# A change to a kernel

A Trainium2 kernel in Tile for eight cores. Each change is traced through the code before it is run; then its result is given, and at the end why.

## The inputs

From the reference program:

~~~python
kernel_name = 'mk_xattn_ffn_d1_seqx_r8_118266'
~~~

The reference program's inputs, by name, type and shape, before any split over the cores:

~~~text
x: bfloat16 [4, 512, 128]
ctx_1024: bfloat16 [4, 77, 128]
L0_xattn_Wq: bfloat16 [1024, 128]
L0_xattn_Wk: bfloat16 [1024, 128]
L0_xattn_Wv: bfloat16 [1024, 128]
L0_xattn_Wo: bfloat16 [128, 1024]
L0_xattn_bo: bfloat16 [128]
L0_ffn_W_router: bfloat16 [128, 8]
L0_ffn_b_router: bfloat16 [8]
L0_ffn_W1: bfloat16 [8, 128, 512]
L0_ffn_b1: bfloat16 [8, 512]
L0_ffn_W2: bfloat16 [8, 512, 128]
L0_ffn_b2: bfloat16 [8, 128]
~~~

## The kernel

This version passes the check below.

~~~python
import concourse.tile as tile
import concourse.bass as bass
from concourse import mybir
from concourse.masks import make_identity
BF = mybir.dt.bfloat16
F32 = mybir.dt.float32
U32 = mybir.dt.uint32
ALU = mybir.AluOpType
ACTF = mybir.ActivationFunctionType
H, DH, NK, E, FC = 16, 64, 77, 8, 4
ROWS = H * NK
NM = (ROWS + 127) // 128
HG = [(0, 6), (6, 5), (11, 5)]
SLOTS = []
for _m in range(NM):
    for _h in range(_m * 128 // NK, (min(ROWS, _m * 128 + 128) - 1) // NK + 1):
        SLOTS.append((_m, _h))
NS = len(SLOTS)
def input_shard_spec():
    return {
        "x": (("core_a", "core_b"), "hbm", None),
        "ctx_1024": (("core_a", "core_b"), None, None),
    }
def kernel(tc, ins, outs):
    nc = tc.nc
    out = outs[0]
    with (
        tc.sbuf_pool(name="sb", bufs=1) as sb,
        tc.sbuf_pool(name="wk", bufs=2) as wk,
        tc.sbuf_pool(name="ff", bufs=3) as ff,
        tc.psum_pool(name="ps", bufs=8) as pp,
    ):
        def ps32():
            return pp.tile([128, 512], F32, name="ps")
        def ps16():
            return pp.tile([128, 1024], BF, name="ps")
        x_sb = sb.tile([128, 2, 128], BF, name="x_sb")
        wk_sb = sb.tile([128, 4, 2, 128], BF, name="wk_sb")
        wq_sb = sb.tile([128, 4, 2, 128], BF, name="wq_sb")
        wv_sb = sb.tile([128, 4, 2, 128], BF, name="wv_sb")
        wo_sb = sb.tile([128, 1024], BF, name="wo_sb")
        ctx_sb = sb.tile([NK, 128], BF, name="ctx_sb")
        wr_sb = sb.tile([128, 8], BF, name="wr_sb")
        bo_sb = sb.tile([1, 128], BF, name="bo_sb")
        boT = sb.tile([128, 1], BF, name="boT")
        br_sb = sb.tile([1, 8], BF, name="br_sb")
        b1_sb = sb.tile([8, 512], BF, name="b1_sb")
        b2_sb = sb.tile([1, E, 128], BF, name="b2_sb")
        w1_sb = sb.tile([128, E, 512], BF, name="w1_sb")
        w2_sb = sb.tile([128, E, 4, 128], BF, name="w2_sb")
        def wview(k):
            return ins[k][:, :].rearrange("(g p k) c -> p g k c", g=4, p=128)
        nc.sync.dma_start(out=x_sb[:], in_=ins["x"][0, :, :].rearrange("(p t) d -> p t d", p=128))
        nc.scalar.dma_start(out=ctx_sb[:], in_=ins["ctx_1024"][0, :, :])
        nc.sync.dma_start(out=wk_sb[:], in_=wview("L0_xattn_Wk"))
        nc.sync.dma_start(out=wq_sb[:], in_=wview("L0_xattn_Wq"))
        nc.sync.dma_start(out=wv_sb[:], in_=wview("L0_xattn_Wv"))
        nc.sync.dma_start(out=wo_sb[:], in_=ins["L0_xattn_Wo"][:, :])
        nc.gpsimd.dma_start(out=wr_sb[:], in_=ins["L0_ffn_W_router"][:, :])
        nc.gpsimd.dma_start(out=b1_sb[:], in_=ins["L0_ffn_b1"][:, :])
        nc.gpsimd.dma_start(out=boT[:], in_=ins["L0_xattn_bo"][:].unsqueeze(1))
        nc.gpsimd.dma_start(out=bo_sb[:], in_=ins["L0_xattn_bo"][:].unsqueeze(0))
        nc.gpsimd.dma_start(out=br_sb[:], in_=ins["L0_ffn_b_router"][:].unsqueeze(0))
        nc.gpsimd.dma_start(out=b2_sb[:], in_=ins["L0_ffn_b2"][:, :].unsqueeze(0))
        for e0, e1 in ((0, 2), (2, 4), (4, 8)):
            nc.sync.dma_start(out=w1_sb[:, e0:e1, :], in_=ins["L0_ffn_W1"][e0:e1, :, :].rearrange("e d f -> d e f"))
            nc.sync.dma_start(out=w2_sb[:, e0:e1, :, :], in_=ins["L0_ffn_W2"][e0:e1, :, :].rearrange("e (p c) d -> p e c d", p=128))
        nc.scalar.preload_act_table_set("natural_log_exp_and_others")
        ident = sb.tile([128, 128], BF, name="ident")
        make_identity(nc, ident[:])
        ones = sb.tile([128, 128], BF, name="ones")
        nc.vector.memset(ones[:], 1.0)
        eps = sb.tile([128, 1], F32, name="eps")
        nc.vector.memset(eps[:], 1e-5)
        zc = sb.tile([128, 128 + NK + 128], BF, name="zc")
        nc.vector.memset(zc[:], 0.0)
        v_blk = sb.tile([128, NS, DH + 1], BF, name="v_blk")
        sel = sb.tile([128, NM, H], BF, name="sel")
        nc.gpsimd.memset(sel[:], 1.0)
        for cop, base, mul in ((ALU.is_ge, 0, 1), (ALU.is_ge, NK - 1, -1)):
            nc.gpsimd.affine_select(out=sel[:], in_=sel[:], compare_op=cop, fill=0.0, base=base,
                                    pattern=[[mul * 128, NM], [-mul * NK, H]], channel_multiplier=mul)
        s0 = 0
        for m in range(NM):
            n = sum(1 for a, _ in SLOTS if a == m)
            h0 = SLOTS[s0][1]
            nc.gpsimd.tensor_copy(out=v_blk[:, s0 : s0 + n, DH], in_=sel[:, m, h0 : h0 + n])
            s0 += n
        iota8 = sb.tile([128, E], F32, name="iota8")
        for e in range(E):
            nc.gpsimd.memset(iota8[:, e : e + 1], float(e))
        def ln_stats(src):
            st = wk.tile([128, 6], F32, name="st")
            nc.vector.bn_stats(out=st[:], in_=src)
            mv = wk.tile([128, 2], F32, name="mv")
            nc.vector.bn_aggr(out=mv[:], in_=st[:])
            lnv = wk.tile([128, 1], F32, name="lnv")
            rs = wk.tile([128, 1], F32, name="rs")
            nc.scalar.activation(out=lnv[:], in_=mv[:, 1:2], func=ACTF.Ln, bias=eps[:])
            nc.scalar.activation(out=rs[:], in_=lnv[:], func=ACTF.Exp, scale=-0.5)
            return mv, rs
        xnT = sb.tile([128, 2, 128], BF, name="xnT")
        xrT = sb.tile([128, 2, 128], BF, name="xrT")
        pxn, pxr = ps16(), ps16()
        for t in range(2):
            mv, rs = ln_stats(x_sb[:, t, :])
            xn = wk.tile([128, 128], BF, name="xn")
            nc.vector.tensor_scalar(out=xn[:], in0=x_sb[:, t, :], scalar1=mv[:, 0:1], scalar2=rs[:], op0=ALU.subtract, op1=ALU.mult)
            nc.tensor.transpose(out=pxn[:, t * 128 : (t + 1) * 128], in_=xn[:], identity=ident[:])
            nc.tensor.transpose(out=pxr[:, t * 128 : (t + 1) * 128], in_=x_sb[:, t, :], identity=ident[:])
        nc.vector.tensor_copy(out=xnT[:].rearrange("p t i -> p (t i)"), in_=pxn[:, :256])
        nc.scalar.copy(out=xrT[:].rearrange("p t i -> p (t i)"), in_=pxr[:, :256])
        ps = ps16()
        nc.tensor.transpose(out=ps[:, :NK], in_=ctx_sb[:], identity=ident[:NK, :NK])
        nc.vector.tensor_copy(out=zc[:, 128 : 128 + NK], in_=ps[:, :NK])
        ctxT = zc[:, 128 : 128 + NK]
        wkT = sb.tile([128, 1024], BF, name="wkT")
        ps = ps16()
        for i in range(8):
            nc.tensor.transpose(out=ps[:, i * 128 : (i + 1) * 128], in_=wk_sb[:, i // 2, i % 2, :], identity=ident[:])
        nc.vector.tensor_copy(out=wkT[:, :512], in_=ps[:, :512])
        nc.scalar.copy(out=wkT[:, 512:], in_=ps[:, 512:])
        kT = sb.tile([128, 4, 2, NK], BF, name="kT")
        for hf in range(2):
            ps = ps32()
            for i in range(4):
                nc.tensor.matmul(ps[:, i * NK : (i + 1) * NK], lhsT=wkT[:, (hf * 4 + i) * 128 : (hf * 4 + i + 1) * 128], rhs=ctxT, start=True, stop=True)
            dst = kT[:, hf * 2 : hf * 2 + 2].rearrange("p g k j -> p (g k j)")
            if hf == 0:
                nc.vector.tensor_copy(out=dst, in_=ps[:, : 4 * NK])
            else:
                nc.scalar.copy(out=dst, in_=ps[:, : 4 * NK])
        kp = sb.tile([128, ROWS], BF, name="kp")
        bank = [ps32() for _ in range(4)]
        for g in range(4):
            for k in range(2):
                for q in range(4):
                    p = slice(32 * q, 32 * q + 32)
                    nc.tensor.matmul(bank[q][:, g * NK : (g + 1) * NK], lhsT=wq_sb[p, g, k, :], rhs=kT[p, g, k, :], start=(k == 0), stop=(k == 1), tile_position=(32 * q, 0))
        for q in range(4):
            dst = kp[:, q * 4 * NK : (q + 1) * 4 * NK]
            if q % 2 == 0:
                nc.vector.tensor_copy(out=dst, in_=bank[q][:, : 4 * NK])
            else:
                nc.scalar.copy(out=dst, in_=bank[q][:, : 4 * NK])
        wvT = sb.tile([128, 1024], BF, name="wvT")
        ps = ps16()
        for i in range(8):
            nc.tensor.transpose(out=ps[:, i * 128 : (i + 1) * 128], in_=wv_sb[:, i // 2, i % 2, :], identity=ident[:])
        nc.vector.tensor_copy(
            out=wvT[:].rearrange("c (q i r) -> c i q r", q=4, i=8),
            in_=ps[:].rearrange("c (i q r) -> c i q r", q=4, i=8),
        )
        for b0 in range(0, NS, 8):
            n = min(8, NS - b0)
            ps = ps32()
            for i in range(n):
                m, h = SLOTS[b0 + i]
                off = 128 + m * 128 - NK * h
                nc.tensor.matmul(ps[:, i * 64 : (i + 1) * 64], lhsT=zc[:, off : off + 128], rhs=wvT[:, h * 64 : (h + 1) * 64], start=True, stop=True)
            src = ps[:, : n * 64].rearrange("p (s d) -> p s d", s=n)
            if b0 % 16 == 0:
                nc.vector.tensor_copy(out=v_blk[:, b0 : b0 + n, 0:DH], in_=src)
            else:
                nc.scalar.copy(out=v_blk[:, b0 : b0 + n, 0:DH], in_=src)
        woX = sb.tile([128, 8, 136], BF, name="woX")
        wov = wo_sb[:].rearrange("o (g q r k) -> o q g k r", g=4, q=4, r=32)
        wop = sb.tile([128, 8, 128], BF, name="wop")
        for q in range(4):
            for g in range(2):
                nc.gpsimd.tensor_copy(
                    out=wop[:, 2 * q + g, :].rearrange("o (g k r) -> o g k r", g=2, k=2),
                    in_=wov[:, q, 2 * g : 2 * g + 2],
                )
        ps = ps16()
        pg = ps32()
        for a in range(8):
            nc.tensor.transpose(out=ps[:, a * 128 : (a + 1) * 128], in_=wop[:, a, :], identity=ident[:])
            nc.tensor.matmul(pg[:, a * 8 : (a + 1) * 8], lhsT=wop[:, a, :], rhs=wr_sb[:], start=True, stop=True)
        nc.vector.tensor_copy(out=woX[:, :, 0:128], in_=ps[:].rearrange("p (a o) -> p a o", a=8))
        nc.vector.tensor_copy(out=woX[:, :, 128:136], in_=pg[:, :64].rearrange("p (a o) -> p a o", a=8))
        b1T = sb.tile([128, 4, E], F32, name="b1T")
        ps = ps16()
        b1v = b1_sb[:].rearrange("e (p c) -> e c p", c=4)
        for c in range(4):
            nc.tensor.transpose(out=ps[:, c * 8 : (c + 1) * 8], in_=b1v[:, c, :], identity=ident[:8, :8])
        nc.vector.tensor_copy(out=b1T[:].rearrange("p c e -> p (c e)"), in_=ps[:, :32])
        boB = sb.tile([128, 128], BF, name="boB")
        nc.gpsimd.tensor_copy(out=boB[:], in_=boT[:].broadcast_to([128, 128]))
        ncs = sb.tile([128, E], F32, name="ncs")
        brb = sb.tile([128, E], F32, name="brb")
        ps = ps32()
        nc.tensor.matmul(ps[:, 0:8], lhsT=ones[:], rhs=wr_sb[:], start=True, stop=True)
        nc.tensor.matmul(ps[:, 8:16], lhsT=ones[0:1, :], rhs=br_sb[:], start=True, stop=True)
        nc.scalar.mul(out=ncs[:], in_=ps[:, 0:8], mul=-1.0)
        nc.scalar.copy(out=brb[:], in_=ps[:, 8:16])
        x2 = sb.tile([128, 2, 128], F32, name="x2")
        ynT = sb.tile([128, 2, 128], BF, name="ynT")
        wgt = sb.tile([128, 2, E], F32, name="wgt")
        ets = []
        for t in range(2):
            et = sb.tile([128, NM, 128], BF, name=f"et{t}")
            for m0 in range(0, NM, 4):
                n = min(4, NM - m0)
                ps = ps32()
                for i in range(n):
                    r = min(128, ROWS - (m0 + i) * 128)
                    nc.tensor.matmul(ps[:r, i * 128 : (i + 1) * 128], lhsT=kp[:, (m0 + i) * 128 : (m0 + i) * 128 + r], rhs=xnT[:, t, :], start=True, stop=True)
                nf = n if (m0 + n) * 128 <= ROWS else n - 1
                nc.scalar.activation(out=et[:, m0 : m0 + nf, :].rearrange("j m i -> j (m i)"), in_=ps[:, : nf * 128], func=ACTF.Exp, scale=DH ** -0.5)
                if nf < n:
                    r = ROWS - (NM - 1) * 128
                    nc.scalar.activation(out=et[:r, NM - 1, :], in_=ps[:r, nf * 128 : n * 128], func=ACTF.Exp, scale=DH ** -0.5)
            ets.append(et)
        for t in range(2):
            et = ets[t]
            ob = wk.tile([128, H, DH], BF, name="ob")
            for h0, n in HG:
                ps = ps32()
                idx = [s for s, (m, h) in enumerate(SLOTS) if h0 <= h < h0 + n]
                runs = []
                for s in idx:
                    if runs and SLOTS[runs[-1][0]][0] == SLOTS[s][0]:
                        runs[-1][1] += 1
                    else:
                        runs.append([s, 1])
                for j, (s, c) in enumerate(runs):
                    m, h = SLOTS[s]
                    r = min(128, ROWS - m * 128)
                    nc.tensor.matmul(ps[:, (h - h0) * 65 : (h - h0 + c) * 65], lhsT=et[:r, m, :], rhs=v_blk[:r, s : s + c, :].rearrange("p s d -> p (s d)"), start=(j == 0), stop=(j == len(runs) - 1), skip_group_check=True)
                pv3 = ps[:, : n * 65].rearrange("p (h d) -> p h d", h=n)
                rc = wk.tile([128, 6, 1], F32, name="rc")
                nc.vector.reciprocal(out=rc[:, :n, :], in_=pv3[:, :, 64:65])
                nc.vector.tensor_tensor(out=ob[:, h0 : h0 + n, :], in0=pv3[:, :, 0:64], in1=rc[:, :n, :].broadcast_to([128, n, 64]), op=ALU.mult)
            obf = ob[:].rearrange("p h d -> p (h d)")
            pt = ps16()
            for g in range(8):
                nc.tensor.transpose(out=pt[:, g * 128 : (g + 1) * 128], in_=obf[:, g * 128 : (g + 1) * 128], identity=ident[:])
            oT = wk.tile([128, 1024], BF, name="oT")
            nc.scalar.copy(out=oT[:, :512], in_=pt[:, :512])
            nc.vector.tensor_copy(out=oT[:, 512:], in_=pt[:, 512:])
            pa = ps32()
            nc.tensor.matmul(pa[:, 0:128], lhsT=ones[0:1, :], rhs=bo_sb[:], start=True, stop=False, skip_group_check=True)
            nc.tensor.matmul(pa[:, 128:136], lhsT=boB[:], rhs=wr_sb[:], start=False, stop=False, skip_group_check=True)
            nc.tensor.matmul(pa[:, 0:128], lhsT=ident[:], rhs=x_sb[:, t, :], start=False, stop=False, skip_group_check=True)
            nc.tensor.matmul(pa[:, 128:136], lhsT=xrT[:, t, :], rhs=wr_sb[:], start=False, stop=False, skip_group_check=True)
            for g in range(8):
                nc.tensor.matmul(pa[:, 0:136], lhsT=oT[:, g * 128 : (g + 1) * 128], rhs=woX[:, g, :], start=False, stop=(g == 7), skip_group_check=True)
            mv, rs = ln_stats(pa[:, 0:128])
            yn = wk.tile([128, 128], BF, name="yn")
            nc.vector.tensor_scalar(out=yn[:], in0=pa[:, 0:128], scalar1=mv[:, 0:1], scalar2=rs[:], op0=ALU.subtract, op1=ALU.mult)
            py = ps16()
            nc.tensor.transpose(out=py[:, 0:128], in_=yn[:], identity=ident[:])
            nc.vector.tensor_copy(out=ynT[:, t, :], in_=py[:, 0:128])
            lg0 = wk.tile([128, E], F32, name="lg0")
            nc.vector.scalar_tensor_tensor(out=lg0[:], in0=ncs[:], scalar=mv[:, 0:1], in1=pa[:, 128:136], op0=ALU.mult, op1=ALU.add)
            lg = wk.tile([128, E], F32, name="lg")
            nc.vector.scalar_tensor_tensor(out=lg[:], in0=lg0[:], scalar=rs[:], in1=brb[:], op0=ALU.mult, op1=ALU.add)
            nc.scalar.copy(out=x2[:, t, :], in_=pa[:, 0:128])
            m8 = wk.tile([128, 8], F32, name="m8")
            nc.vector.max(out=m8[:], in_=lg[:])
            ix = wk.tile([128, 8], U32, name="ix")
            nc.vector.max_index(out=ix[:], in_max=m8[:], in_values=lg[:])
            dl = wk.tile([128, 1], F32, name="dl")
            nc.gpsimd.tensor_tensor(out=dl[:], in0=m8[:, 1:2], in1=m8[:, 0:1], op=ALU.subtract)
            ex = wk.tile([128, 1], F32, name="ex")
            nc.scalar.activation(out=ex[:], in_=dl[:], func=ACTF.Exp)
            ixf = wk.tile([128, 2], F32, name="ixf")
            nc.gpsimd.tensor_copy(out=ixf[:], in_=ix[:, 0:2])
            w01 = wk.tile([128, 2], F32, name="w01")
            den = wk.tile([128, 1], F32, name="den")
            nc.gpsimd.tensor_scalar(out=den[:], in0=ex[:], scalar1=1.0, scalar2=None, op0=ALU.add)
            nc.vector.reciprocal(out=w01[:, 0:1], in_=den[:])
            nc.gpsimd.tensor_tensor(out=w01[:, 1:2], in0=w01[:, 0:1], in1=ex[:], op=ALU.mult)
            wa = wk.tile([128, 2, E], F32, name="wa")
            for k in range(2):
                nc.gpsimd.tensor_scalar(out=wa[:, k, :], in0=iota8[:], scalar1=ixf[:, k : k + 1], scalar2=w01[:, k : k + 1], op0=ALU.is_equal, op1=ALU.mult)
            nc.gpsimd.tensor_tensor(out=wgt[:, t, :], in0=wa[:, 0, :], in1=wa[:, 1, :], op=ALU.add)
        ynT_f = ynT[:].rearrange("c t i -> c (t i)")
        res = sb.tile([128, 2, 128], BF, name="res")
        acc = x2
        for e in range(E):
            hT = ff.tile([128, 4, 256], BF, name="hT")
            w1v = w1_sb[:, e, :].rearrange("d (p c) -> d c p", c=4)
            for hf in range(2):
                ph = ps32()
                for i in range(2):
                    nc.tensor.matmul(ph[:, i * 256 : (i + 1) * 256], lhsT=w1v[:, hf * 2 + i, :], rhs=ynT_f, start=True, stop=True)
                for i in range(2):
                    c = hf * 2 + i
                    if (e * 4 + c) % 8 in (1, 4, 6):
                        nc.vector.tensor_scalar(out=hT[:, c, :], in0=ph[:, i * 256 : (i + 1) * 256], scalar1=b1T[:, c, e : e + 1], scalar2=0.0, op0=ALU.add, op1=ALU.max)
                    else:
                        nc.scalar.activation(out=hT[:, c, :], in_=ph[:, i * 256 : (i + 1) * 256], func=ACTF.Relu, bias=b1T[:, c, e : e + 1])
            py = ps32()
            for t in range(2):
                o = py[:, t * 128 : (t + 1) * 128]
                nc.tensor.matmul(o, lhsT=ones[0:1, :], rhs=b2_sb[:, e, :], start=True, stop=False)
                for c in range(FC):
                    nc.tensor.matmul(o, lhsT=hT[:, c, t * 128 : (t + 1) * 128], rhs=w2_sb[:, e, c, :], start=False, stop=(c == FC - 1))
            if e < E - 1:
                yw = ff.tile([128, 2, 128], F32, name="yw")
                nc.vector.tensor_tensor(out=yw[:], in0=py[:, :256].rearrange("p (t d) -> p t d", t=2), in1=wgt[:, :, e : e + 1].broadcast_to([128, 2, 128]), op=ALU.mult)
                acc2 = ff.tile([128, 2, 128], F32, name="acc")
                nc.gpsimd.tensor_tensor(out=acc2[:], in0=acc[:], in1=yw[:], op=ALU.add)
                acc = acc2
            else:
                for t in range(2):
                    nc.vector.scalar_tensor_tensor(out=res[:, t, :], in0=py[:, t * 128 : (t + 1) * 128], scalar=wgt[:, t, e : e + 1], in1=acc[:, t, :], op0=ALU.mult, op1=ALU.add)
        every = sb.tile([128, 8, 256], BF, name="every")
        with tc.collective(replica_groups=[list(range(8))], shared_outs=[every[:]], sems=1) as cc:
            (recv,) = cc.sems
            inc = cc.remote_dma_broadcast_einops(every[:], res[:].rearrange("p t d -> p (t d)"), remote_sem=recv, repeat="R p f -> S p R f")
            cc.wait_inc(recv, inc, acquire=[every[:]])
        nc.sync.dma_start(
            out=out[:, :, :].flatten().rearrange("(r p f) -> p r f", r=8, p=128),
            in_=every[:],
        )
~~~

## The check

Each version is built for the chip and then run in the instruction-level simulator with its race detector on. The run must end, and the outputs must be finite and agree with the reference within bounds. A version can fail by a data race, a semaphore race, a deadlock, NaN or inf, wrong values, a read of memory that it has not written, or a refusal by the build. The simulator fills memory that was never written with NaN and refuses most reads of bytes that still belong to an earlier tile. Tile gives a tile its slot at its first write; tiles of one tag take their slots in the order in which the code first writes them, while other ready work may be reordered; a deadlock over slots is found when the kernel is built.

## Change 1, to the kernel above

~~~diff
--- before.py
+++ after.py
@@ -24,16 +24,27 @@
 def kernel(tc, ins, outs):
     nc = tc.nc
     out = outs[0]
+    PE, ACT, DVE = mybir.EngineType.PE, mybir.EngineType.Activation, mybir.EngineType.DVE
     with (
         tc.sbuf_pool(name="sb", bufs=1) as sb,
         tc.sbuf_pool(name="wk", bufs=2) as wk,
-        tc.sbuf_pool(name="ff", bufs=3) as ff,
-        tc.psum_pool(name="ps", bufs=8) as pp,
+        tc.sbuf_pool(name="ff", bufs=4) as ff,
+        tc.psum_pool(name="ps", bufs=7) as pp,
+        tc.psum_pool(name="pw", bufs=1) as pwm,
+        tc.manual_schedule(engines={PE, ACT, DVE}),
     ):
         def ps32():
             return pp.tile([128, 512], F32, name="ps")
         def ps16():
             return pp.tile([128, 1024], BF, name="ps")
+        ones = sb.tile([128, 128], BF, name="ones")
+        nc.vector.memset(ones[:], 1.0)
+        wsrc = sb.tile([128, 512], BF, name="wsrc")
+        nc.vector.memset(wsrc[:], 0.0)
+        wps = pwm.tile([128, 512], F32, name="wps")
+        def warm(n, cols=512):
+            for _ in range(n):
+                nc.tensor.matmul(wps[:, :cols], lhsT=ones[:], rhs=wsrc[:, :cols], start=True, stop=True)
         x_sb = sb.tile([128, 2, 128], BF, name="x_sb")
         wk_sb = sb.tile([128, 4, 2, 128], BF, name="wk_sb")
         wq_sb = sb.tile([128, 4, 2, 128], BF, name="wq_sb")
@@ -41,45 +52,49 @@
         wo_sb = sb.tile([128, 1024], BF, name="wo_sb")
         ctx_sb = sb.tile([NK, 128], BF, name="ctx_sb")
         wr_sb = sb.tile([128, 8], BF, name="wr_sb")
-        bo_sb = sb.tile([1, 128], BF, name="bo_sb")
+        boP = sb.tile([128, 128], BF, name="boP")
         boT = sb.tile([128, 1], BF, name="boT")
-        br_sb = sb.tile([1, 8], BF, name="br_sb")
+        brP = sb.tile([128, 8], BF, name="brP")
         b1_sb = sb.tile([8, 512], BF, name="b1_sb")
-        b2_sb = sb.tile([1, E, 128], BF, name="b2_sb")
+        b2P = sb.tile([128, 128], BF, name="b2P")
         w1_sb = sb.tile([128, E, 512], BF, name="w1_sb")
         w2_sb = sb.tile([128, E, 4, 128], BF, name="w2_sb")
+        ident = sb.tile([128, 128], BF, name="ident")
+        make_identity(nc, ident[:])
         def wview(k):
             return ins[k][:, :].rearrange("(g p k) c -> p g k c", g=4, p=128)
         nc.sync.dma_start(out=x_sb[:], in_=ins["x"][0, :, :].rearrange("(p t) d -> p t d", p=128))
         nc.scalar.dma_start(out=ctx_sb[:], in_=ins["ctx_1024"][0, :, :])
+        nc.scalar.preload_act_table_set("natural_log_exp_and_others")
         nc.sync.dma_start(out=wk_sb[:], in_=wview("L0_xattn_Wk"))
         nc.sync.dma_start(out=wq_sb[:], in_=wview("L0_xattn_Wq"))
         nc.sync.dma_start(out=wv_sb[:], in_=wview("L0_xattn_Wv"))
         nc.sync.dma_start(out=wo_sb[:], in_=ins["L0_xattn_Wo"][:, :])
-        nc.gpsimd.dma_start(out=wr_sb[:], in_=ins["L0_ffn_W_router"][:, :])
-        nc.gpsimd.dma_start(out=b1_sb[:], in_=ins["L0_ffn_b1"][:, :])
-        nc.gpsimd.dma_start(out=boT[:], in_=ins["L0_xattn_bo"][:].unsqueeze(1))
-        nc.gpsimd.dma_start(out=bo_sb[:], in_=ins["L0_xattn_bo"][:].unsqueeze(0))
-        nc.gpsimd.dma_start(out=br_sb[:], in_=ins["L0_ffn_b_router"][:].unsqueeze(0))
-        nc.gpsimd.dma_start(out=b2_sb[:], in_=ins["L0_ffn_b2"][:, :].unsqueeze(0))
+        nc.sync.dma_start(out=wr_sb[:], in_=ins["L0_ffn_W_router"][:, :])
         for e0, e1 in ((0, 2), (2, 4), (4, 8)):
             nc.sync.dma_start(out=w1_sb[:, e0:e1, :], in_=ins["L0_ffn_W1"][e0:e1, :, :].rearrange("e d f -> d e f"))
             nc.sync.dma_start(out=w2_sb[:, e0:e1, :, :], in_=ins["L0_ffn_W2"][e0:e1, :, :].rearrange("e (p c) d -> p e c d", p=128))
-        nc.scalar.preload_act_table_set("natural_log_exp_and_others")
-        ident = sb.tile([128, 128], BF, name="ident")
-        make_identity(nc, ident[:])
-        ones = sb.tile([128, 128], BF, name="ones")
-        nc.vector.memset(ones[:], 1.0)
         eps = sb.tile([128, 1], F32, name="eps")
         nc.vector.memset(eps[:], 1e-5)
         zc = sb.tile([128, 128 + NK + 128], BF, name="zc")
         nc.vector.memset(zc[:], 0.0)
+        nc.vector.memset(boP[:], 0.0)
+        nc.vector.memset(brP[:], 0.0)
+        nc.vector.memset(b2P[:], 0.0)
+        wgb = [sb.tile([128, 128], BF, name=f"wgb{t}") for t in range(2)]
+        for t in range(2):
+            nc.vector.memset(wgb[t][:], 0.0)
         v_blk = sb.tile([128, NS, DH + 1], BF, name="v_blk")
         sel = sb.tile([128, NM, H], BF, name="sel")
         nc.gpsimd.memset(sel[:], 1.0)
         for cop, base, mul in ((ALU.is_ge, 0, 1), (ALU.is_ge, NK - 1, -1)):
             nc.gpsimd.affine_select(out=sel[:], in_=sel[:], compare_op=cop, fill=0.0, base=base,
                                     pattern=[[mul * 128, NM], [-mul * NK, H]], channel_multiplier=mul)
+        nc.gpsimd.dma_start(out=boT[:], in_=ins["L0_xattn_bo"][:].unsqueeze(1))
+        nc.gpsimd.dma_start(out=b1_sb[:], in_=ins["L0_ffn_b1"][:, :])
+        nc.gpsimd.dma_start(out=boP[0:1, :], in_=ins["L0_xattn_bo"][:].unsqueeze(0))
+        nc.gpsimd.dma_start(out=brP[0:1, :], in_=ins["L0_ffn_b_router"][:].unsqueeze(0))
+        nc.gpsimd.dma_start(out=b2P[0:8, :], in_=ins["L0_ffn_b2"][:, :])
         s0 = 0
         for m in range(NM):
             n = sum(1 for a, _ in SLOTS if a == m)
@@ -89,47 +104,63 @@
         iota8 = sb.tile([128, E], F32, name="iota8")
         for e in range(E):
             nc.gpsimd.memset(iota8[:, e : e + 1], float(e))
-        def ln_stats(src):
+        boB = sb.tile([128, 128], BF, name="boB")
+        nc.gpsimd.tensor_copy(out=boB[:], in_=boT[:].broadcast_to([128, 128]))
+        def evac(eng, out, in_):
+            if eng is ACT:
+                nc.scalar.copy(out=out, in_=in_)
+            else:
+                nc.vector.tensor_copy(out=out, in_=in_)
+        def rstd(mv):
+            lnv = wk.tile([128, 1], F32, name="lnv")
+            rs = wk.tile([128, 1], F32, name="rs")
+            nc.scalar.activation(out=lnv[:], in_=mv[:, 1:2], func=ACTF.Ln, bias=eps[:])
+            nc.scalar.activation(out=rs[:], in_=lnv[:], func=ACTF.Exp, scale=-0.5)
+            return rs
+        def stats(src):
             st = wk.tile([128, 6], F32, name="st")
             nc.vector.bn_stats(out=st[:], in_=src)
             mv = wk.tile([128, 2], F32, name="mv")
             nc.vector.bn_aggr(out=mv[:], in_=st[:])
-            lnv = wk.tile([128, 1], F32, name="lnv")
-            rs = wk.tile([128, 1], F32, name="rs")
-            nc.scalar.activation(out=lnv[:], in_=mv[:, 1:2], func=ACTF.Ln, bias=eps[:])
-            nc.scalar.activation(out=rs[:], in_=lnv[:], func=ACTF.Exp, scale=-0.5)
-            return mv, rs
+            return mv
+        warm(6)
         xnT = sb.tile([128, 2, 128], BF, name="xnT")
         xrT = sb.tile([128, 2, 128], BF, name="xrT")
-        pxn, pxr = ps16(), ps16()
-        for t in range(2):
-            mv, rs = ln_stats(x_sb[:, t, :])
-            xn = wk.tile([128, 128], BF, name="xn")
-            nc.vector.tensor_scalar(out=xn[:], in0=x_sb[:, t, :], scalar1=mv[:, 0:1], scalar2=rs[:], op0=ALU.subtract, op1=ALU.mult)
-            nc.tensor.transpose(out=pxn[:, t * 128 : (t + 1) * 128], in_=xn[:], identity=ident[:])
+        xn = sb.tile([128, 2, 128], BF, name="xn")
+        mvs = [stats(x_sb[:, t, :]) for t in range(2)]
+        rss = [rstd(mvs[t]) for t in range(2)]
+        pc = ps16()
+        nc.tensor.transpose(out=pc[:, :NK], in_=ctx_sb[:], identity=ident[:NK, :NK])
+        nc.vector.tensor_copy(out=zc[:, 128 : 128 + NK], in_=pc[:, :NK])
+        ctxT = zc[:, 128 : 128 + NK]
+        pxr = ps16()
+        for t in range(2):
             nc.tensor.transpose(out=pxr[:, t * 128 : (t + 1) * 128], in_=x_sb[:, t, :], identity=ident[:])
+        for t in range(2):
+            nc.vector.tensor_scalar(out=xn[:, t, :], in0=x_sb[:, t, :], scalar1=mvs[t][:, 0:1], scalar2=rss[t][:], op0=ALU.subtract, op1=ALU.mult)
+        nc.scalar.copy(out=xrT[:].rearrange("p t i -> p (t i)"), in_=pxr[:, :256])
+        warm(2)
+        wkT = sb.tile([128, 1024], BF, name="wkT")
+        pk = [ps16(), ps16()]
+        for i in range(8):
+            nc.tensor.transpose(out=pk[i // 4][:, i % 4 * 128 : (i % 4 + 1) * 128], in_=wk_sb[:, i // 2, i % 2, :], identity=ident[:])
+        pxn = ps16()
+        for t in range(2):
+            nc.tensor.transpose(out=pxn[:, t * 128 : (t + 1) * 128], in_=xn[:, t, :], identity=ident[:])
+        evac(DVE, wkT[:, :512], pk[0][:, :512])
+        evac(ACT, wkT[:, 512:], pk[1][:, :512])
         nc.vector.tensor_copy(out=xnT[:].rearrange("p t i -> p (t i)"), in_=pxn[:, :256])
-        nc.scalar.copy(out=xrT[:].rearrange("p t i -> p (t i)"), in_=pxr[:, :256])
-        ps = ps16()
-        nc.tensor.transpose(out=ps[:, :NK], in_=ctx_sb[:], identity=ident[:NK, :NK])
-        nc.vector.tensor_copy(out=zc[:, 128 : 128 + NK], in_=ps[:, :NK])
-        ctxT = zc[:, 128 : 128 + NK]
-        wkT = sb.tile([128, 1024], BF, name="wkT")
-        ps = ps16()
-        for i in range(8):
-            nc.tensor.transpose(out=ps[:, i * 128 : (i + 1) * 128], in_=wk_sb[:, i // 2, i % 2, :], identity=ident[:])
-        nc.vector.tensor_copy(out=wkT[:, :512], in_=ps[:, :512])
-        nc.scalar.copy(out=wkT[:, 512:], in_=ps[:, 512:])
+        warm(2)
         kT = sb.tile([128, 4, 2, NK], BF, name="kT")
         for hf in range(2):
             ps = ps32()
             for i in range(4):
                 nc.tensor.matmul(ps[:, i * NK : (i + 1) * NK], lhsT=wkT[:, (hf * 4 + i) * 128 : (hf * 4 + i + 1) * 128], rhs=ctxT, start=True, stop=True)
-            dst = kT[:, hf * 2 : hf * 2 + 2].rearrange("p g k j -> p (g k j)")
-            if hf == 0:
-                nc.vector.tensor_copy(out=dst, in_=ps[:, : 4 * NK])
-            else:
-                nc.scalar.copy(out=dst, in_=ps[:, : 4 * NK])
+            evac((DVE, ACT)[hf], kT[:, hf * 2 : hf * 2 + 2].rearrange("p g k j -> p (g k j)"), ps[:, : 4 * NK])
+        wvT = sb.tile([128, 1024], BF, name="wvT")
+        pvt = ps16()
+        for i in range(8):
+            nc.tensor.transpose(out=pvt[:, i * 128 : (i + 1) * 128], in_=wv_sb[:, i // 2, i % 2, :], identity=ident[:])
         kp = sb.tile([128, ROWS], BF, name="kp")
         bank = [ps32() for _ in range(4)]
         for g in range(4):
@@ -138,135 +169,133 @@
                     p = slice(32 * q, 32 * q + 32)
                     nc.tensor.matmul(bank[q][:, g * NK : (g + 1) * NK], lhsT=wq_sb[p, g, k, :], rhs=kT[p, g, k, :], start=(k == 0), stop=(k == 1), tile_position=(32 * q, 0))
         for q in range(4):
-            dst = kp[:, q * 4 * NK : (q + 1) * 4 * NK]
-            if q % 2 == 0:
-                nc.vector.tensor_copy(out=dst, in_=bank[q][:, : 4 * NK])
-            else:
-                nc.scalar.copy(out=dst, in_=bank[q][:, : 4 * NK])
-        wvT = sb.tile([128, 1024], BF, name="wvT")
-        ps = ps16()
-        for i in range(8):
-            nc.tensor.transpose(out=ps[:, i * 128 : (i + 1) * 128], in_=wv_sb[:, i // 2, i % 2, :], identity=ident[:])
+            evac((DVE, ACT, DVE, ACT)[q], kp[:, q * 4 * NK : (q + 1) * 4 * NK], bank[q][:, : 4 * NK])
         nc.vector.tensor_copy(
             out=wvT[:].rearrange("c (q i r) -> c i q r", q=4, i=8),
-            in_=ps[:].rearrange("c (i q r) -> c i q r", q=4, i=8),
+            in_=pvt[:].rearrange("c (i q r) -> c i q r", q=4, i=8),
         )
-        for b0 in range(0, NS, 8):
+        warm(2)
+        ets = [sb.tile([128, NM, 128], BF, name=f"et{t}") for t in range(2)]
+        def scores(t, m0):
+            n = min(4, NM - m0)
+            ps = ps32()
+            for i in range(n):
+                r = min(128, ROWS - (m0 + i) * 128)
+                nc.tensor.matmul(ps[:r, i * 128 : (i + 1) * 128], lhsT=kp[:, (m0 + i) * 128 : (m0 + i) * 128 + r], rhs=xnT[:, t, :], start=True, stop=True)
+            nf = n if (m0 + n) * 128 <= ROWS else n - 1
+            nc.scalar.activation(out=ets[t][:, m0 : m0 + nf, :].rearrange("j m i -> j (m i)"), in_=ps[:, : nf * 128], func=ACTF.Exp, scale=DH ** -0.5)
+            if nf < n:
+                r = ROWS - (NM - 1) * 128
+                nc.scalar.activation(out=ets[t][:r, NM - 1, :], in_=ps[:r, nf * 128 : n * 128], func=ACTF.Exp, scale=DH ** -0.5)
+        def vblock(b0, eng):
             n = min(8, NS - b0)
             ps = ps32()
             for i in range(n):
                 m, h = SLOTS[b0 + i]
                 off = 128 + m * 128 - NK * h
                 nc.tensor.matmul(ps[:, i * 64 : (i + 1) * 64], lhsT=zc[:, off : off + 128], rhs=wvT[:, h * 64 : (h + 1) * 64], start=True, stop=True)
-            src = ps[:, : n * 64].rearrange("p (s d) -> p s d", s=n)
-            if b0 % 16 == 0:
-                nc.vector.tensor_copy(out=v_blk[:, b0 : b0 + n, 0:DH], in_=src)
-            else:
-                nc.scalar.copy(out=v_blk[:, b0 : b0 + n, 0:DH], in_=src)
+            evac(eng, v_blk[:, b0 : b0 + n, 0:DH], ps[:, : n * 64].rearrange("p (s d) -> p s d", s=n))
+        scores(0, 0)
+        scores(0, 4)
+        vblock(0, DVE)
+        scores(0, 8)
+        vblock(8, DVE)
+        vblock(16, ACT)
+        vblock(24, DVE)
+        scores(1, 0)
+        scores(1, 4)
+        scores(1, 8)
         woX = sb.tile([128, 8, 136], BF, name="woX")
         wov = wo_sb[:].rearrange("o (g q r k) -> o q g k r", g=4, q=4, r=32)
-        wop = sb.tile([128, 8, 128], BF, name="wop")
-        for q in range(4):
-            for g in range(2):
-                nc.gpsimd.tensor_copy(
-                    out=wop[:, 2 * q + g, :].rearrange("o (g k r) -> o g k r", g=2, k=2),
-                    in_=wov[:, q, 2 * g : 2 * g + 2],
-                )
-        ps = ps16()
         pg = ps32()
-        for a in range(8):
-            nc.tensor.transpose(out=ps[:, a * 128 : (a + 1) * 128], in_=wop[:, a, :], identity=ident[:])
-            nc.tensor.matmul(pg[:, a * 8 : (a + 1) * 8], lhsT=wop[:, a, :], rhs=wr_sb[:], start=True, stop=True)
-        nc.vector.tensor_copy(out=woX[:, :, 0:128], in_=ps[:].rearrange("p (a o) -> p a o", a=8))
+        for hf in range(2):
+            ps = ps16()
+            for i in range(4):
+                a = hf * 4 + i
+                w = wov[:, a // 2, 2 * (a % 2) : 2 * (a % 2) + 2]
+                nc.tensor.transpose(out=ps[:, i * 128 : (i + 1) * 128], in_=w, identity=ident[:])
+                nc.tensor.matmul(pg[:, a * 8 : (a + 1) * 8], lhsT=w, rhs=wr_sb[:], start=True, stop=True)
+            nc.vector.tensor_copy(out=woX[:, hf * 4 : hf * 4 + 4, 0:128], in_=ps[:, :512].rearrange("p (a o) -> p a o", a=4))
+        nc.tensor.matmul(pg[:, 64:72], lhsT=ones[:], rhs=wr_sb[:], start=True, stop=True)
+        nc.tensor.matmul(pg[:, 72:80], lhsT=ones[:], rhs=brP[:], start=True, stop=True)
         nc.vector.tensor_copy(out=woX[:, :, 128:136], in_=pg[:, :64].rearrange("p (a o) -> p a o", a=8))
-        b1T = sb.tile([128, 4, E], F32, name="b1T")
-        ps = ps16()
-        b1v = b1_sb[:].rearrange("e (p c) -> e c p", c=4)
-        for c in range(4):
-            nc.tensor.transpose(out=ps[:, c * 8 : (c + 1) * 8], in_=b1v[:, c, :], identity=ident[:8, :8])
-        nc.vector.tensor_copy(out=b1T[:].rearrange("p c e -> p (c e)"), in_=ps[:, :32])
-        boB = sb.tile([128, 128], BF, name="boB")
-        nc.gpsimd.tensor_copy(out=boB[:], in_=boT[:].broadcast_to([128, 128]))
         ncs = sb.tile([128, E], F32, name="ncs")
         brb = sb.tile([128, E], F32, name="brb")
-        ps = ps32()
-        nc.tensor.matmul(ps[:, 0:8], lhsT=ones[:], rhs=wr_sb[:], start=True, stop=True)
-        nc.tensor.matmul(ps[:, 8:16], lhsT=ones[0:1, :], rhs=br_sb[:], start=True, stop=True)
-        nc.scalar.mul(out=ncs[:], in_=ps[:, 0:8], mul=-1.0)
-        nc.scalar.copy(out=brb[:], in_=ps[:, 8:16])
+        nc.vector.tensor_scalar(out=ncs[:], in0=pg[:, 64:72], scalar1=-1.0, scalar2=None, op0=ALU.mult)
+        nc.vector.tensor_copy(out=brb[:], in_=pg[:, 72:80])
+        b1T = sb.tile([128, 4, E], F32, name="b1T")
         x2 = sb.tile([128, 2, 128], F32, name="x2")
         ynT = sb.tile([128, 2, 128], BF, name="ynT")
         wgt = sb.tile([128, 2, E], F32, name="wgt")
-        ets = []
-        for t in range(2):
-            et = sb.tile([128, NM, 128], BF, name=f"et{t}")
-            for m0 in range(0, NM, 4):
-                n = min(4, NM - m0)
-                ps = ps32()
-                for i in range(n):
-                    r = min(128, ROWS - (m0 + i) * 128)
-                    nc.tensor.matmul(ps[:r, i * 128 : (i + 1) * 128], lhsT=kp[:, (m0 + i) * 128 : (m0 + i) * 128 + r], rhs=xnT[:, t, :], start=True, stop=True)
-                nf = n if (m0 + n) * 128 <= ROWS else n - 1
-                nc.scalar.activation(out=et[:, m0 : m0 + nf, :].rearrange("j m i -> j (m i)"), in_=ps[:, : nf * 128], func=ACTF.Exp, scale=DH ** -0.5)
-                if nf < n:
-                    r = ROWS - (NM - 1) * 128
-                    nc.scalar.activation(out=et[:r, NM - 1, :], in_=ps[:r, nf * 128 : n * 128], func=ACTF.Exp, scale=DH ** -0.5)
-            ets.append(et)
-        for t in range(2):
-            et = ets[t]
-            ob = wk.tile([128, H, DH], BF, name="ob")
-            for h0, n in HG:
-                ps = ps32()
-                idx = [s for s, (m, h) in enumerate(SLOTS) if h0 <= h < h0 + n]
-                runs = []
-                for s in idx:
-                    if runs and SLOTS[runs[-1][0]][0] == SLOTS[s][0]:
+        obs = [sb.tile([128, H, DH], BF, name=f"ob{t}") for t in range(2)]
+        oTs = [sb.tile([128, 1024], BF, name=f"oT{t}") for t in range(2)]
+        wT = [sb.tile([128, 128], BF, name=f"wT{t}") for t in range(2)]
+        pas, pos, lnm = {}, {}, {}
+        def pv_mm(t, gi):
+            h0, n = HG[gi]
+            ps = ps32()
+            pos[t, gi] = ps
+            runs = []
+            for s, (m, h) in enumerate(SLOTS):
+                if h0 <= h < h0 + n:
+                    if runs and SLOTS[runs[-1][0]][0] == m:
                         runs[-1][1] += 1
                     else:
                         runs.append([s, 1])
-                for j, (s, c) in enumerate(runs):
-                    m, h = SLOTS[s]
-                    r = min(128, ROWS - m * 128)
-                    nc.tensor.matmul(ps[:, (h - h0) * 65 : (h - h0 + c) * 65], lhsT=et[:r, m, :], rhs=v_blk[:r, s : s + c, :].rearrange("p s d -> p (s d)"), start=(j == 0), stop=(j == len(runs) - 1), skip_group_check=True)
-                pv3 = ps[:, : n * 65].rearrange("p (h d) -> p h d", h=n)
-                rc = wk.tile([128, 6, 1], F32, name="rc")
-                nc.vector.reciprocal(out=rc[:, :n, :], in_=pv3[:, :, 64:65])
-                nc.vector.tensor_tensor(out=ob[:, h0 : h0 + n, :], in0=pv3[:, :, 0:64], in1=rc[:, :n, :].broadcast_to([128, n, 64]), op=ALU.mult)
-            obf = ob[:].rearrange("p h d -> p (h d)")
+            for j, (s, c) in enumerate(runs):
+                m, h = SLOTS[s]
+                r = min(128, ROWS - m * 128)
+                nc.tensor.matmul(ps[:, (h - h0) * 65 : (h - h0 + c) * 65], lhsT=ets[t][:r, m, :], rhs=v_blk[:r, s : s + c, :].rearrange("p s d -> p (s d)"), start=(j == 0), stop=(j == len(runs) - 1), skip_group_check=True)
+        def norm(t, gi):
+            h0, n = HG[gi]
+            pv3 = pos[t, gi][:, : n * 65].rearrange("p (h d) -> p h d", h=n)
+            rc = ff.tile([128, 6, 1], F32, name="rc")
+            nc.vector.reciprocal(out=rc[:, :n, :], in_=pv3[:, :, 64:65])
+            nc.vector.tensor_tensor(out=obs[t][:, h0 : h0 + n, :], in0=pv3[:, :, 0:64], in1=rc[:, :n, :].broadcast_to([128, n, 64]), op=ALU.mult)
+        def o_transpose(t, hf):
+            obf = obs[t][:].rearrange("p h d -> p (h d)")
             pt = ps16()
-            for g in range(8):
-                nc.tensor.transpose(out=pt[:, g * 128 : (g + 1) * 128], in_=obf[:, g * 128 : (g + 1) * 128], identity=ident[:])
-            oT = wk.tile([128, 1024], BF, name="oT")
-            nc.scalar.copy(out=oT[:, :512], in_=pt[:, :512])
-            nc.vector.tensor_copy(out=oT[:, 512:], in_=pt[:, 512:])
+            for i in range(4):
+                g = hf * 4 + i
+                nc.tensor.transpose(out=pt[:, i * 128 : (i + 1) * 128], in_=obf[:, g * 128 : (g + 1) * 128], identity=ident[:])
+            nc.scalar.copy(out=oTs[t][:, hf * 512 : (hf + 1) * 512], in_=pt[:, :512])
+        def proj_start(t):
             pa = ps32()
-            nc.tensor.matmul(pa[:, 0:128], lhsT=ones[0:1, :], rhs=bo_sb[:], start=True, stop=False, skip_group_check=True)
+            pas[t] = pa
+            nc.tensor.matmul(pa[:, 0:128], lhsT=ones[:], rhs=boP[:], start=True, stop=False, skip_group_check=True)
             nc.tensor.matmul(pa[:, 128:136], lhsT=boB[:], rhs=wr_sb[:], start=False, stop=False, skip_group_check=True)
             nc.tensor.matmul(pa[:, 0:128], lhsT=ident[:], rhs=x_sb[:, t, :], start=False, stop=False, skip_group_check=True)
             nc.tensor.matmul(pa[:, 128:136], lhsT=xrT[:, t, :], rhs=wr_sb[:], start=False, stop=False, skip_group_check=True)
-            for g in range(8):
-                nc.tensor.matmul(pa[:, 0:136], lhsT=oT[:, g * 128 : (g + 1) * 128], rhs=woX[:, g, :], start=False, stop=(g == 7), skip_group_check=True)
-            mv, rs = ln_stats(pa[:, 0:128])
+        def proj(t, hf):
+            for g in range(hf * 4, hf * 4 + 4):
+                nc.tensor.matmul(pas[t][:, 0:136], lhsT=oTs[t][:, g * 128 : (g + 1) * 128], rhs=woX[:, g, :], start=False, stop=(g == 7), skip_group_check=True)
+        def yn_make(t):
             yn = wk.tile([128, 128], BF, name="yn")
-            nc.vector.tensor_scalar(out=yn[:], in0=pa[:, 0:128], scalar1=mv[:, 0:1], scalar2=rs[:], op0=ALU.subtract, op1=ALU.mult)
+            mv, rs = lnm[t]
+            nc.vector.tensor_scalar(out=yn[:], in0=pas[t][:, 0:128], scalar1=mv[:, 0:1], scalar2=rs[:], op0=ALU.subtract, op1=ALU.mult)
             py = ps16()
             nc.tensor.transpose(out=py[:, 0:128], in_=yn[:], identity=ident[:])
-            nc.vector.tensor_copy(out=ynT[:, t, :], in_=py[:, 0:128])
+            nc.scalar.copy(out=ynT[:, t, :], in_=py[:, 0:128])
+        rt = {}
+        def router_a(t):
+            mv, rs = lnm[t]
             lg0 = wk.tile([128, E], F32, name="lg0")
-            nc.vector.scalar_tensor_tensor(out=lg0[:], in0=ncs[:], scalar=mv[:, 0:1], in1=pa[:, 128:136], op0=ALU.mult, op1=ALU.add)
+            nc.vector.scalar_tensor_tensor(out=lg0[:], in0=ncs[:], scalar=mv[:, 0:1], in1=pas[t][:, 128:136], op0=ALU.mult, op1=ALU.add)
             lg = wk.tile([128, E], F32, name="lg")
             nc.vector.scalar_tensor_tensor(out=lg[:], in0=lg0[:], scalar=rs[:], in1=brb[:], op0=ALU.mult, op1=ALU.add)
-            nc.scalar.copy(out=x2[:, t, :], in_=pa[:, 0:128])
             m8 = wk.tile([128, 8], F32, name="m8")
             nc.vector.max(out=m8[:], in_=lg[:])
             ix = wk.tile([128, 8], U32, name="ix")
             nc.vector.max_index(out=ix[:], in_max=m8[:], in_values=lg[:])
             dl = wk.tile([128, 1], F32, name="dl")
             nc.gpsimd.tensor_tensor(out=dl[:], in0=m8[:, 1:2], in1=m8[:, 0:1], op=ALU.subtract)
+            ixf = wk.tile([128, 2], F32, name="ixf")
+            nc.gpsimd.tensor_copy(out=ixf[:], in_=ix[:, 0:2])
+            rt[t] = dl, ixf
+        def router_b(t):
+            dl, ixf = rt[t]
             ex = wk.tile([128, 1], F32, name="ex")
             nc.scalar.activation(out=ex[:], in_=dl[:], func=ACTF.Exp)
-            ixf = wk.tile([128, 2], F32, name="ixf")
-            nc.gpsimd.tensor_copy(out=ixf[:], in_=ix[:, 0:2])
             w01 = wk.tile([128, 2], F32, name="w01")
             den = wk.tile([128, 1], F32, name="den")
             nc.gpsimd.tensor_scalar(out=den[:], in0=ex[:], scalar1=1.0, scalar2=None, op0=ALU.add)
@@ -276,37 +305,92 @@
             for k in range(2):
                 nc.gpsimd.tensor_scalar(out=wa[:, k, :], in0=iota8[:], scalar1=ixf[:, k : k + 1], scalar2=w01[:, k : k + 1], op0=ALU.is_equal, op1=ALU.mult)
             nc.gpsimd.tensor_tensor(out=wgt[:, t, :], in0=wa[:, 0, :], in1=wa[:, 1, :], op=ALU.add)
+            nc.gpsimd.tensor_copy(out=wgb[t][:, 0:E], in_=wgt[:, t, :])
+        def b2_mix_a(t):
+            pw = ps16()
+            nc.tensor.transpose(out=pw[:, 0:128], in_=wgb[t][:], identity=ident[:])
+            nc.scalar.copy(out=wT[t][:], in_=pw[:, 0:128])
+        def b2_mix_b(t):
+            nc.tensor.matmul(pas[t][:, 0:128], lhsT=wT[t][:], rhs=b2P[:], start=False, stop=True, skip_group_check=True)
+            nc.scalar.copy(out=x2[:, t, :], in_=pas[t][:, 0:128])
+        for gi in range(3):
+            pv_mm(0, gi)
+            norm(0, gi)
+        proj_start(0)
+        pv_mm(1, 0)
+        o_transpose(0, 0)
+        pv_mm(1, 1)
+        o_transpose(0, 1)
+        norm(1, 0)
+        norm(1, 1)
+        pv_mm(1, 2)
+        proj(0, 0)
+        proj(0, 1)
+        norm(1, 2)
+        proj_start(1)
+        o_transpose(1, 0)
+        mv = stats(pas[0][:, 0:128])
+        lnm[0] = mv, rstd(mv)
+        o_transpose(1, 1)
+        yn_make(0)
+        router_a(0)
+        proj(1, 0)
+        proj(1, 1)
+        mv = stats(pas[1][:, 0:128])
+        lnm[1] = mv, rstd(mv)
+        router_b(0)
+        warm(2)
+        yn_make(1)
+        router_a(1)
+        pb1 = ps16()
+        b1v = b1_sb[:].rearrange("e (p c) -> e c p", c=4)
+        for c in range(4):
+            nc.tensor.transpose(out=pb1[:, c * 8 : (c + 1) * 8], in_=b1v[:, c, :], identity=ident[:8, :8])
+        nc.vector.tensor_copy(out=b1T[:].rearrange("p c e -> p (c e)"), in_=pb1[:, :32])
         ynT_f = ynT[:].rearrange("c t i -> c (t i)")
         res = sb.tile([128, 2, 128], BF, name="res")
-        acc = x2
-        for e in range(E):
-            hT = ff.tile([128, 4, 256], BF, name="hT")
+        hTs = {}
+        ACC = [x2]
+        def ffn1(e):
             w1v = w1_sb[:, e, :].rearrange("d (p c) -> d c p", c=4)
             for hf in range(2):
                 ph = ps32()
                 for i in range(2):
                     nc.tensor.matmul(ph[:, i * 256 : (i + 1) * 256], lhsT=w1v[:, hf * 2 + i, :], rhs=ynT_f, start=True, stop=True)
+                hT = ff.tile([128, 2, 256], BF, name=f"hT{hf}")
+                hTs[e, hf] = hT
                 for i in range(2):
                     c = hf * 2 + i
-                    if (e * 4 + c) % 8 in (1, 4, 6):
-                        nc.vector.tensor_scalar(out=hT[:, c, :], in0=ph[:, i * 256 : (i + 1) * 256], scalar1=b1T[:, c, e : e + 1], scalar2=0.0, op0=ALU.add, op1=ALU.max)
+                    if hf == 1 and e % 4 != 3:
+                        nc.vector.tensor_scalar(out=hT[:, i, :], in0=ph[:, i * 256 : (i + 1) * 256], scalar1=b1T[:, c, e : e + 1], scalar2=0.0, op0=ALU.add, op1=ALU.max)
                     else:
-                        nc.scalar.activation(out=hT[:, c, :], in_=ph[:, i * 256 : (i + 1) * 256], func=ACTF.Relu, bias=b1T[:, c, e : e + 1])
+                        nc.scalar.activation(out=hT[:, i, :], in_=ph[:, i * 256 : (i + 1) * 256], func=ACTF.Relu, bias=b1T[:, c, e : e + 1])
+        def ffn2(e):
             py = ps32()
             for t in range(2):
                 o = py[:, t * 128 : (t + 1) * 128]
-                nc.tensor.matmul(o, lhsT=ones[0:1, :], rhs=b2_sb[:, e, :], start=True, stop=False)
                 for c in range(FC):
-                    nc.tensor.matmul(o, lhsT=hT[:, c, t * 128 : (t + 1) * 128], rhs=w2_sb[:, e, c, :], start=False, stop=(c == FC - 1))
+                    nc.tensor.matmul(o, lhsT=hTs[e, c // 2][:, c % 2, t * 128 : (t + 1) * 128], rhs=w2_sb[:, e, c, :], start=(c == 0), stop=(c == FC - 1))
             if e < E - 1:
                 yw = ff.tile([128, 2, 128], F32, name="yw")
                 nc.vector.tensor_tensor(out=yw[:], in0=py[:, :256].rearrange("p (t d) -> p t d", t=2), in1=wgt[:, :, e : e + 1].broadcast_to([128, 2, 128]), op=ALU.mult)
                 acc2 = ff.tile([128, 2, 128], F32, name="acc")
-                nc.gpsimd.tensor_tensor(out=acc2[:], in0=acc[:], in1=yw[:], op=ALU.add)
-                acc = acc2
+                nc.gpsimd.tensor_tensor(out=acc2[:], in0=ACC[0][:], in1=yw[:], op=ALU.add)
+                ACC[0] = acc2
             else:
                 for t in range(2):
-                    nc.vector.scalar_tensor_tensor(out=res[:, t, :], in0=py[:, t * 128 : (t + 1) * 128], scalar=wgt[:, t, e : e + 1], in1=acc[:, t, :], op0=ALU.mult, op1=ALU.add)
+                    nc.vector.scalar_tensor_tensor(out=res[:, t, :], in0=py[:, t * 128 : (t + 1) * 128], scalar=wgt[:, t, e : e + 1], in1=ACC[0][:, t, :], op0=ALU.mult, op1=ALU.add)
+        ffn1(0)
+        router_b(1)
+        ffn1(1)
+        for t in range(2):
+            b2_mix_a(t)
+        for t in range(2):
+            b2_mix_b(t)
+        for e in range(E):
+            if e + 2 < E:
+                ffn1(e + 2)
+            ffn2(e)
         every = sb.tile([128, 8, 256], BF, name="every")
         with tc.collective(replica_groups=[list(range(8))], shared_outs=[every[:]], sems=1) as cc:
             (recv,) = cc.sems
~~~

### Trace

1. Hunks in order.
 - Pools: `ff` goes from 3 to 4 buffers, `ps` from 8 to 7, new `pw` with 1, and `tc.manual_schedule` covers PE, ACT and DVE. New tiles `ones` (moved up), `wsrc`, `wps`, and `warm`.
 - Inputs: `bo_sb`, `br_sb`, `b2_sb` become zero-padded `boP`, `brP`, `b2P`; loads are reordered; `wgb` is added.
 - Helpers: `evac`, `rstd`, `stats`. The LN and `wkT` code is reordered, with `pk` as two banks.
 - `wvT` transposes move before the `bank` matmuls; scores and `v_blk` become functions.
 - `wop` is removed; strided `wov` slices feed PE directly. `pg` also takes columns 64:80.
 - Attention is split into `pv_mm`, `norm`, `o_transpose`, `proj_start`, `proj`, `yn_make`, `router_a/b`, `b2_mix_a/b`.
 - The FFN is pipelined two experts ahead, with `hT0`/`hT1` tags and no per-expert bias matmul.

2. Space. PSUM: 7 + 1 = 8 banks; each `ps` tile is 512×4 or 1024×2 = 2048 bytes, and `wps` is 2048. This fits exactly. SBUF holds about 8 KiB each of `w1_sb` and `w2_sb` plus small tiles, far below 208 KiB.

3. New padded operands. `nc.vector.memset(boP[:], 0.0)` precedes `nc.gpsimd.dma_start(out=boP[0:1, :], ...)`; likewise `brP[0:1]` and `b2P[0:8]`. The overlapping writes are tracked and the memset is traced first. `ones[:]` against `boP` sums 128 rows, of which only row 0 is nonzero, so each token receives bo. `brP` works the same way. No row is left unwritten.

4. `warm` reads `ones` and `wsrc`, both memset first on DVE, and writes `wps`, which nothing reads. All writes are in-order matmuls on PE and share a bank with nothing else.

5. Early order. DVE: stats twice, `pc` copy, two `xn`, `wkT` half, `xnT`. ACT: `rstd` twice, `xrT`, `wkT` second half. PE: warm, `pc`, `pxr`, warm, eight wk transposes, `pxn`. Does PE wait on something behind it? `pxn` needs `xn`, which needs `rstd` (no PE) and the `pc` copy (PE earlier). No cycle. The `mv` and `rs` tags hold two live tiles each in 2 buffers; the third `mv` is written in attention, after `xn` has read the first.

6. PSUM slots up to `kp`: pc, pxr, pk0, pk1, pxn, kT0, kT1 fill seven. `pvt` is the eighth and takes a slot after `pc` has been copied, whose reader is earlier on DVE. The four banks join `pvt`: five live, with the older tiles' evacuations all earlier in program order. `wvT` is copied after the `kp` evacuations and needs only `pvt`. The row tiles `tile_position=(32 * q, 0)` still write separate banks, as the Trainium skill's PSUM page requires for concurrent row tiles.

7. Slots. m = 0..9 contribute 2,3,2,3,3,2,3,3,2,2 = 25 entries, so NS = 25. `vblock` calls at 0, 8, 16, 24 cover 8+8+8+1. `scores` at 0, 4, 8 cover 4+4+2 blocks; in the last, nf = 1 and r = 1232−1152 = 80. Every `v_blk` column below 64 is written; column 64 comes from `sel`. `ets[t][:r, m, :]` stays within the written 80 rows for m = 9.

8. `wov` directly on PE. `w = wov[:, a // 2, 2 * (a % 2) : 2 * (a % 2) + 2]` is [128, 2, 2, 32] with steps 256, 1, 2: 128 elements, three free dimensions. Is it legal as a stationary operand? The SBUF page of the Trainium skill gives an operand one start address and up to four step/count pairs, partitions from dim 0, so three later steps fit. The step order g, k, r matches the order of the old `wop` columns, so values agree. For the matmul, `pg[:, a*8:...]` has 128 rows and 8 columns, matching. Whether the builder's shape check on transpose or lhsT accepts more than two dimensions is not shown. This stays a refusal risk.

9. `pg` receives ten `start=True` groups at disjoint columns. A start clears bits, not data, and no group accumulates later, so columns 0:80 keep their values. `ncs` and `brb` are read on DVE at 64:72 and 72:80. One PSUM input each; legal.

10. Attention slots. Allocations: pos00, pos01, pos02, pa0, pos10, pt, pos11, pt, pos12, pa1, pt, pt, py, ... `pa0` lives until `b2_mix_b(0)`, over more than seven later allocations. Would that block? Strict rotation would return to it; the scheduler instead allocates slots from a free pool, so only the live count matters. At the second `pt`, seven earlier tiles could be live, but pos00 is released by `norm(0,0)`, earlier on DVE and dependent only on earlier PE work. Later the live set is pa0, pa1 plus at most a few, each released by earlier-listed readers. No cycle.

11. `pa` bits. `proj_start` opens columns 0:128 with `start=True`, clearing the bank. The `boB` matmul at 128:136 finds clear bits and overwrites; the rest add. After `stop` at g = 7, `b2_mix_b` adds with `start=False`: the PSUM page says the last flag has no effect and bits stay until the next first-matmul in that bank. The tile stays live, so nobody clears them. The mix therefore adds onto the residual.

12. Is the bias added before LN reads `pa`? `stats`, `yn_make` and `router_a` read `pas[t]` earlier in program order than `b2_mix_b(t)`, so the write waits for them. `x2` is copied afterwards and holds residual + Σ wgt·b2. The removed per-expert `b2_sb` matmul was multiplied by the same `wgt`; the sum matches, apart from bf16 rounding of the weights. `wgb` columns 8:128 are zero, so `wT` rows 8:128 are zero, finite against zero rows of `b2P`.

13. Router order. ACT: oT(1,0), rstd0, oT(1,1), ynT0, rstd1, ex0, ynT1. DVE: stats0, yn0, router_a0, stats1, reciprocal 0, yn1, router_a1, `b1T`. ex0 needs `dl` from GpSimd after router_a0, which does not need ACT's later work. PE: py0 needs yn0 before proj(1); stats1 follows. Closed. `wk` tags have at most two live tiles, one per t.

14. FFN. `ffn1(0)` reads `b1T`, evacuated earlier on DVE, and both halves of `ynT`. `router_b(1)` follows on ACT and DVE; `wgt` and `wgb[1]` come before `b2_mix_a(1)`. PE waits for GpSimd there, whose chain needs only ACT and DVE work already listed. hT tags: before `ffn2(e)`, experts e, e+1, e+2 are live, 3 of 4. For e = 0: `ffn1(2)`, `ffn2(0)`; middle e = 3: `ffn1(5)`, `ffn2(3)`; for 6 and 7 nothing new is made. `hTs[e, c // 2][:, c % 2, ...]` selects c = 0..3 properly. `start=(c == 0)` for t = 1 clears bits after t = 0 finished; harmless.

15. `acc` and `yw` have 4 buffers with short chains; `ACC[0]` starts at `x2`, complete before the first add. `res` is written at e = 7 and the unchanged collective reads it.

16. Weighing. No race, slot cycle, stale read or arithmetic change was found. The riskiest new accesses are the late `start=False` into `pas[t]`, closed by the persistent bits of a still-live bank, and the four-dimensional `w` on PE, which the operand encoding permits but whose builder check is unseen. The forecast is that the version passes, with a build refusal over `w` as the main alternative.

Verdict before the run: it passes the check (chance of passing: 77 in 100).

### Result

The version was refused by the build.

~~~text
AssertionError: matmul: the stationary operand (lhsT) lowers to [[1024, 128], [256, 2], [1, 2], [2, 32]], which must be a [K, M] pattern with exactly one free dimension (got 4 dims including the partition dim); slice or rearrange lhsT so its free dims merge (the compiler back end: "RHS AP can only have one free dimension")
~~~

## Trying a fix

Step 8 left this risk open. The lowered `w` has [256, 2], [1, 2], [2, 32] behind its partition pair [1024, 128]: three free dimensions that cannot merge, where `lhsT` may have one. Packed `wop` on GpSimd serves both uses of `w`; other printed stationary operands have one.

~~~diff
--- before.py
+++ after.py
@@ -208,4 +208,11 @@
         woX = sb.tile([128, 8, 136], BF, name="woX")
         wov = wo_sb[:].rearrange("o (g q r k) -> o q g k r", g=4, q=4, r=32)
+        wop = sb.tile([128, 8, 128], BF, name="wop")
+        for q in range(4):
+            for g in range(2):
+                nc.gpsimd.tensor_copy(
+                    out=wop[:, 2 * q + g, :].rearrange("o (g k r) -> o g k r", g=2, k=2),
+                    in_=wov[:, q, 2 * g : 2 * g + 2],
+                )
         pg = ps32()
         for hf in range(2):
@@ -213,5 +220,5 @@
             for i in range(4):
                 a = hf * 4 + i
-                w = wov[:, a // 2, 2 * (a % 2) : 2 * (a % 2) + 2]
+                w = wop[:, a, :]
                 nc.tensor.transpose(out=ps[:, i * 128 : (i + 1) * 128], in_=w, identity=ident[:])
                 nc.tensor.matmul(pg[:, a * 8 : (a + 1) * 8], lhsT=w, rhs=wr_sb[:], start=True, stop=True)
~~~

Each `wop[:, a, :]` is 128 adjacent columns in the same g, k, r order, so `lhsT` has one free dimension and the values stay. The copies add 2 KiB per partition and wait only for the `wo_sb` load, so they close no cycle with PE, ACT or DVE. The main remaining risk is a second fault in the manually ordered attention or FFN that the refusal hid; the recount of slots found none. Chance of passing: 85 in 100.

The patched version passed the check.

The run confirms that packing `w` into `wop` lets the build accept the kernel and that outputs, slots and order hold in the simulator; the patched version was not run on a chip. The patch cures the fault. It gives up one part of the change, the removal of `wop`: eight GpSimd copies and 2 KiB per partition return, and PE waits for them. The same packing could sit on DVE or ACT.

## Why change 1 failed

The deciding rule comes from the build's message: a matmul's `lhsT` is one partition dimension and a single free dimension, after dims that can merge have merged. A step of 1 over 2 followed by a step of 2 over 32 cannot merge in that order. Before the change `wop` protected these lines: GpSimd had already written the permuted columns side by side, so `wop[:, a, :]` was 128 contiguous columns.

On a chip. The build refuses this version, so no program exists and nothing reaches a chip.

The trace in hindsight. Step 8 derived the right steps, 256, 1 and 2, and then held that "partitions from dim 0, so three later steps fit". It applied the general operand encoding of up to four step/count pairs to a stationary operand, whose rule in the build is narrower. It left "This stays a refusal risk", and step 16 ranked that below a pass.

The printed code hinted at the rule: the passing kernel spent eight GpSimd copies on `wop`, which made each block contiguous. Its strided stationary views, such as `w1v[:, hf * 2 + i, :]` with a step of 4, keep a single free dimension. Removing `wop` called for a check of whether the three dims merge, and they do not.

The deciding counts hold on recount: 25 slots in step 7, eight banks in step 2, and at most three live experts against four buffers of each `hT` tag in step 14. The patched version passed with those parts unchanged, so the refusal hid no second fault that the check finds.

To carry over. When a change deletes a copy that packed a permuted view and hands the view straight to a matmul as `lhsT`, write out its step/count pairs and check that the free dims merge into one. Fitting the general operand encoding is not enough for the stationary operand.
